# A change to a kernel

A Trainium2 kernel in raw Bass for eight cores. Each change is traced through the code before it is run; then its result is given, and at the end why.

## The inputs

From the reference program:

~~~python
kernel_name = 'mk_adaln_d1_jaxref_1024_7e81a6'
def setup_inputs(seed: int = 0):
    np.random.seed(seed)
    _w = jnp.asarray
    def _L0_attn_setup():
        import jax, jax.numpy as jnp
        import numpy as np
        K_HEADS = 16
        key = jax.random.key(seed)
        k1, k2 = jax.random.split(key)
        z = jax.random.normal(k1, (2, 2048, 1024), dtype=jnp.float32)
        W_qkv = jax.random.normal(k2, (3072, 1024), dtype=jnp.float32) * (1.0 / np.sqrt(1024))
        return {'z': z, 'W_qkv': W_qkv}
    _L0_attn_in = _L0_attn_setup()
    def _L0_ffn_setup():
        import jax, jax.numpy as jnp
        import numpy as np
        HIDDEN = 1024
        INNER = 4096
        def _weight_quant(w):
            scale = 1.0 / jnp.clip(jnp.mean(jnp.abs(w)), 1e-05)
            wq = jnp.clip(jnp.round(w * scale), -1.0, 1.0) / scale
            return w + jax.lax.stop_gradient(wq - w)
        def _act_quant(x):
            scale = 127.0 / jnp.clip(jnp.max(jnp.abs(x), axis=-1, keepdims=True), 1e-05)
            xq = jnp.clip(jnp.round(x * scale), -128.0, 127.0) / scale
            return x + jax.lax.stop_gradient(xq - x)
        def _bitlinear(x, w):
            return jnp.einsum('bsi,oi->bso', _act_quant(x), _weight_quant(w))
        key = jax.random.key(seed)
        k0, k1, k2, k3 = jax.random.split(key, 4)
        x = jax.random.normal(k0, (4, 2048, HIDDEN), dtype=jnp.float32)
        w_gate = jax.random.normal(k1, (INNER, HIDDEN), dtype=jnp.float32) / np.sqrt(HIDDEN)
        w_up = jax.random.normal(k2, (INNER, HIDDEN), dtype=jnp.float32) / np.sqrt(HIDDEN)
        w_down = jax.random.normal(k3, (HIDDEN, INNER), dtype=jnp.float32) / np.sqrt(INNER)
        return {'x': x, 'w_gate': w_gate, 'w_up': w_up, 'w_down': w_down}
    _L0_ffn_in = _L0_ffn_setup()
    _L0_c = _w((lambda *s: np.random.randn(*s).astype(np.float32) * 0.05)(8, 1024))
    _L0_wmod = _w((lambda *s: np.random.randn(*s).astype(np.float32) * 0.05)(1024, 6 * 1024) * (1024 ** -0.5))
    _d = {
        "L0_attn_z": _L0_attn_in["z"],
        "L0_attn_W_qkv": _L0_attn_in["W_qkv"],
        "L0_ffn_w_gate": _L0_ffn_in["w_gate"],
        "L0_ffn_w_up": _L0_ffn_in["w_up"],
        "L0_ffn_w_down": _L0_ffn_in["w_down"],
        "L0_c": _L0_c,
        "L0_wmod": _L0_wmod,
    }
    _x0 = _d["L0_attn_z"]
    _d["L0_attn_z"] = jax.random.normal(jax.random.fold_in(jax.random.key(seed), 1), (8, 2048, 1024), dtype=_x0.dtype)
    del _x0
    return _d
~~~

## The kernel

This version passes the check below. Parts that the changes do not touch are left out, as marked.

~~~python
import numpy as np
import concourse.bass as bass
import concourse.mybir as mybir
from collections import defaultdict, deque, namedtuple
from concourse.bass_utils import run_bass_kernel_spmd
F32 = mybir.dt.float32
BF16 = mybir.dt.bfloat16
I32 = mybir.dt.int32
FP8 = mybir.dt.float8e4
AF = mybir.ActivationFunctionType
ALU = mybir.AluOpType
AX = mybir.AxisListType.X
D, T, NH, DH, NI = 1024, 2048, 16, 64, 4096
NP = NH // 2
NDB = D // 128
RND = 1.5 * 2.0 ** 23
EPS = 1e-5
ROOT = float(127 << 22)
INV_ROOT = float(0x5f3759df)
TOP = 320.0
BANK_GAP = 4
NPT = 8
LAST = 32 * 16
NV = 4
NSTG = 5
VP = 72
ON_POOL = (1, 2, 3)
ON_ACT = (range(8), range(8), range(8), (1, 3, 4, 5, 7))
AV_FIRST, AV_STEP = 4.0, 0.9
Job = namedtuple("Job", "kind a b c n cost bank use")
class Plan:
    def __init__(self):
        self.slots = []
        self.jobs = []
        self.jid = {}
        self.proj = defaultdict(list)
        self.av = defaultdict(list)
        self.div = defaultdict(list)
        self.add = defaultdict(list)
        self.x2 = defaultdict(list)
        self.ln = defaultdict(list)
        self.qn = defaultdict(list)
        self.loads = defaultdict(list)
        self.parts = defaultdict(list)
        self.use = {}
# ... lines 46 to 51 left out
    def bank(self, b):
        self.uses[b] += 1
        return b, self.uses[b]
    def job(self, kind, a, b, c, n, cost, bank):
        j = len(self.jobs)
        self.jobs.append(Job(kind, a, b, c, n, cost, *self.bank(bank)))
        self.jid[(kind, a, b, c)] = j
        if kind == "qk":
            self.sqi[(a, b, c)] = len(self.sqi)
        return j
    def make(self):
        order = [("qk", 0, 1, 0), ("v", 0, 0, 0), ("v", 0, 1, 0),
                 ("qk", 0, 1, 1), ("nm", 0, 1, 0), ("v", 0, 2, 0), ("v", 0, 3, 0),
                 ("qk", 0, 1, 2), ("nm", 0, 1, 1), ("v", 0, 4, 0), ("v", 0, 5, 0),
                 ("qk", 0, 1, 3), ("nm", 0, 1, 2), ("v", 0, 6, 0), ("nm", 0, 1, 3),
                 ("qk", 0, 0, 0), ("v", 0, 7, 0), ("nm", 0, 0, 0)]
        size = {"qk": (8, 1.0), "nm": (1, 1.0), "v": (16, 0.5), "sc": (1, 0.5)}
        ends = [0.0] * 4
        for j, o in enumerate(order):
            self.job(*o, *size[o[0]], j % 4)
            ends[j % 4] = 1e-3 * j
            self.proj[("P", (0, 0, 0, 1, 1, 1, 1, 2, 2, 2, 2, 3, 3, 3, 3, 3, 3, 3)[j])].append(
                (j, 0, self.jobs[j].n))
        ended = len(order)
        queue, st = deque(), {"cur": None, "at": 0, "due": 0.0, "ended": ended, "one": False,
                              "now": 0}
        scaled, meaned = set(), set()
        def put(kind, a, b, c, first=False):
            n, cost = size[kind]
            (queue.appendleft if first else queue.append)((kind, a, b, c, n, cost))
            st["due"] += n * cost
        def run(slot, budget):
            used = 0.0
            while used < budget:
                if st["cur"] is None:
                    if not queue:
                        return
                    if budget < 1e6 and st["now"] - min(ends[:2]) < BANK_GAP:
                        return
                    b = 1 if st["one"] or ends[1] < ends[0] else 0
                    st["cur"], st["at"] = self.job(*queue.popleft(), b), 0
                j = st["cur"]
                J = self.jobs[j]
                i0 = st["at"]
                while st["at"] < J.n and used < budget:
                    st["at"] += 1
                    used += J.cost
                    st["due"] -= J.cost
                self.proj[slot].append((j, i0, st["at"]))
                if st["at"] == J.n:
                    ends[J.bank] = st["now"] if budget < 1e6 else st["now"] + 1e-3 * st["ended"]
                    st["ended"] += 1
                    st["cur"] = None
                    if J.kind == "sc":
                        scaled.add(J.a)
        bg = deque()
        for m in range(2):
            bg.extend(("mean", m, k) for k in range(32))
        bg.append(("sum", 0, 0))
        bg.extend(("mod", 0, k) for k in range(24, 48))
        bg.append(("sum", 1, 0))
# ... lines 113 to 135 left out
        def tick(slot, step, start):
            quiet = step not in quiet_at
            for _ in range(len(later)):
                when, what, last = later.popleft()
                if when <= step and quiet and part(slot, *what):
                    bgs["under"] -= last
                else:
                    later.append((when, what, last))
            if start:
                bgs["credit"] += 1
                bgs["ahead"] = start
            if bgs["credit"] and bg and bgs["under"] < NSTG and not held[bgs["n"] % NSTG]:
                bgs["credit"] -= 1
                bgs["under"] += 1
                kind, m, k = bg.popleft()
                if kind in ("mean", "tern"):
                    b = bgs["n"] % NSTG
                    bgs["n"] += 1
                    held[b] = True
                    self.stg_uses[b] += 1
                    self.piece[(kind, m, k)] = (b, self.stg_uses[b])
                if kind != "sum":
                    self.loads[slot].append((kind, m, k))
                ps = {"mean": ["mean"], "tern": ["p1", "p2"], "mod": ["mod"],
                      "sum": ["sum", "scale"] if m != 1 else ["sum", "vb", "scale"]}[kind]
                for i, p in enumerate(ps):
                    later.append((step + bgs["ahead"] + 3 * i, (p, m, k), i == len(ps) - 1))
        def queue_group(c, q):
            if c + 1 == NP:
                todo = [(c, 0, n) for n in ((1, 2), (3,), (), ())[q]]
            elif q < 3:
                todo = [(c, 0, q + 1), (c + 1, 1, q)]
            else:
                todo = [(c + 1, 1, 3), (c + 1, 0, 0)]
            norm = None
            for t in todo:
                put("qk", *t)
                if norm:
                    put("nm", *norm)
                norm = t
            if c // 2 + 1 < NP // 2:
                put("v", c // 2 + 1, c % 2 * 4 + q, 0)
            if norm:
                put("nm", *norm)
        side, qside, ready, x2 = deque(), deque(), set(), set()
        def ln_stage(slot):
            g, name = side.popleft()
            if name in ("turn0", "turn1", "spread"):
                self.use[(name, g)] = self.bank(0)
            if name == "spread":
                ready.add(g)
            if name:
                self.ln[slot].append((g, name))
        def qn_stage(slot):
            g, name = qside.popleft()
            if name in ("maxT", "spread"):
                self.use[("q" + name, g)] = self.bank(1)
            if name:
                self.qn[slot].append((g, name))
        def norm2(g):
            w = []
            if g == 0:
                a = ([["load"]] + [w] * 9 +
                     [["stat0"], ["stat1"], ["root"], ["unit0", "mul0"], w, w, w, ["add0"], w,
                      ["unit1", "mul1"], w, w, ["max0"], ["size0", "add1"], w, ["round0"], w, w,
                      ["max1"], ["size1"], ["turn0"], ["alpha"], ["round1"], w, w, ["turn1"], w,
                      ["spread"]])
            else:
                a = ([["load"], w, w, ["stat0"], ["stat1"], ["root"], ["unit0"], ["mul0"], ["add0"],
                      ["unit1"], ["mul1"], ["max0"], ["size0", "add1"], w, ["round0"], ["max1"],
                      ["size1", "turn0"], ["alpha"], ["round1"], w, ["turn1"], w, ["spread"]])
            side.extend((g, names) for names in a)
        def ln_stages(slot):
            g, names = side.popleft()
            for name in names:
                side.appendleft((g, name))
                ln_stage(slot)
        def quant(g):
            qside.extend((g, n) for n in
                         ["comb", "", "maxT", "", "spread"] + ["q%d" % i for i in range(16)])
        avs = deque(range(LAST))
        step, began = 0, False
        while avs:
            s, slot = step, ("s", step)
            self.slots.append(slot)
            kt = s % 16
            if s < LAST:
                st["now"] = s
                if kt == 0:
                    run(("g", s), 1e9)
                    queue_group(s // 64, s // 16 % 4)
            while avs and avs[0] // 16 * 16 + AV_FIRST + AV_STEP * (avs[0] % 16) <= s and avs[0] <= s - 2:
                a = avs.popleft()
                self.av[slot].append(a)
                if a % 16 == 15:
                    g = a // 16
# ... lines 232 to 235 left out
                    self.add[at].append(g)
                    at = ("s", s + 5) if g < 31 else ("end",)
                    self.x2[at].append(("store", g))
                    if g + 2 < 32:
                        self.x2[("s", s + 8)].append(("load", g + 2))
            if s < LAST:
                run(slot, st["due"] / max(1, 13 - kt))
            if s >= 29 * 16 and 28 in x2 and not queue and st["cur"] is None:
                if not began:
                    began = True
                    st["one"] = True
                    norm2(0)
                if side:
                    ln_stages(slot)
# ... lines 250 to 260 left out
        def hook_a(slot, rate):
            for _ in range(rate):
                if side:
                    ln_stages(slot)
            if qside:
                qn_stage(slot)
            if bg or later:
                hooks[0] += 3
                bgs["credit"] += 1
                tick(slot, step + hooks[0], 4 if bg else None)
                run(slot, 1e9)
        norm2(1)
        for i in range(16):
            hook_a(("A", 0, i), 2)
        while side:
            ln_stages(("pre", 1))
        quant(0)
# ... lines 278 to 304 left out
    def __init__(self, eng):
        self.eng = eng
        self.seen = {}
    def wait_ge(self, sem, count):
        if self.seen.get(sem.name, 0) < count:
            self.eng.wait_ge(sem, count)
            self.seen[sem.name] = count
def build_nc():
    nc = bass.Bass("TRN2", target_bir_lowering=False)
    plan = Plan()
    def din(name, shape, dt=F32):
        return nc.dram_tensor(name, shape, dt, kind="ExternalInput").ap()
# ... lines 317 to 329 left out
    x2_d = nc.dram_tensor("x2d", [T, D], F32, kind="Internal").ap()
    row_d = nc.dram_tensor("rowd", [4, D], F32, kind="Internal").ap()
    td_d = nc.dram_tensor("td", [128, 32768], FP8, kind="Internal").ap()
    out_d = nc.dram_tensor("out", [T, D], F32, kind="ExternalOutput").ap()
    base = -(-nc.sbuf_base // 32) * 32
    KB = 1024
    def at(name, kb, shape, dt):
        return nc.alloc_sbuf_tensor_at(name, shape, dt, offset=base + int(kb * KB))[:]
# ... lines 338 to 379 left out
    PT = [at("PT%d" % i, o + 2 * i, [128, 1024], BF16) for i in range(NPT)]
# ... lines 381 to 415 left out
    psS = nc.alloc_psum_tensor("psS", [128, 2048], F32)[:]
    psV = nc.alloc_psum_tensor("psV", [128, 1024], F32)[:]
    psA, psD = psV[:, 0:512], psV[:, 512:1024]
    psO = psV.rearrange("p (h x) -> p h x", h=2)[:, :, 0:260].rearrange("p h (t e) -> p h t e", e=65)
    psP = nc.alloc_psum_tensor("psP", [128, 1024], F32)[:]
    psT = psP[:, 0:512].bitcast(BF16)
    def bankS(i):
        return psS[:, i * 512:(i + 1) * 512]
    def bankP(i):
        if i > 1:
            return (psA, psD)[i - 2]
        return psP[:, i * 512:(i + 1) * 512]
    def bc4(ap2):
        return ap2.unsqueeze(1).broadcast_to([128, 4, ap2.shape[1]])
    def bc3(ap2, rep):
        return ap2.unsqueeze(1).broadcast_to([128, rep, ap2.shape[1]])
    def half(hd):
        return slice(64 * hd, 64 * hd + 64)
# ... lines 434 to 450 left out
    pe_turn, pe_proj, pe_score, pe_av = sem("pe_turn"), sem("pe_proj"), sem("pe_score"), sem("pe_av")
# ... lines 452 to 455 left out
    act_sq, act_exp = sem("act_sq"), sem("act_exp")
# ... lines 457 to 465 left out
        sem("v_ty"), sem("v_gup"), sem("v_mab"), sem("v_comb"), sem("v_dg2"), sem("v_vq"), sem("v_ot"))
    own_g = sem("own_g")
    fills, x_normp, q_done, p1_done, xo_done = (
        sem("fills"), sem("x_normp"), sem("q_done"), sem("p1_done"), sem("xo_done"))
    aff, siz = sem("aff"), sem("siz")
    stg_free = [sem("stg_free%d" % i) for i in range(NSTG)]
    jobs, jid = plan.jobs, plan.jid
    def k_ready(c, n):
        J = jobs[jid[("qk", c, 1, n)]]
        return out[J.bank], J.use
    def v_ready(c, u):
        J = jobs[jid[("v", c // 2, u, 0)]]
        return out[J.bank], J.use
    def wm_slot(k):
        return k if k < 16 else k % 6
    def wm_count(k):
        return 16 * sum(wm_slot(i) == wm_slot(k) for i in range(k + 1))
    def wm_before(k):
        return max([i + 1 for i in range(k) if wm_slot(i) == wm_slot(k)], default=0)
    steps = plan.slots
    def tensor_program():
        pe, te = View(nc.tensor), nc.tensor
        def turn(n):
# ... lines 489 to 492 left out
            for db in range(8):
                b = db % 4
                if 8 * n + db >= 4:
                    p = 8 * n + db - 4
                    if p // 8 < 3 or p % 8 in ON_ACT[3]:
                        pe.wait_ge(act_turn, min(p, 24) + sum(i < p % 8 for i in ON_ACT[3]) * (p >= 24) + 1)
                    else:
                        pe.wait_ge(turn_v, sum(i not in ON_ACT[3] for i in range(p % 8)) + 1)
                for i in range(4):
                    t = n * 4 + i
# ... lines 503 to 505 left out
        def take(b, use):
            if use > 1:
                pe.wait_ge(out[b], use - 1)
        def proj(j, i0, i1):
            J = jobs[j]
# ... lines 511 to 545 left out
        def scores(s):
            g, kt = s // 16, s % 16
            c, q = g // 4, g % 4
            b = s % 2
            if s >= 2:
                pe.wait_ge(act_exp, s - 1)
            pe.wait_ge(*k_ready(c, kt // 4))
            pe.wait_ge(q_done, 4 * c + q + 1)
            for hd in range(2):
                ins = te.matmul(bankS(2 * b + hd), Kz[c % 2][hd][:, kt * 128:(kt + 1) * 128],
                                Qz[g % 3][hd], start=True, stop=True)
            ins.then_inc(pe_score, 1)
# ... lines 558 to 575 left out
        def norm2(g, stage):
            if stage[:4] == "turn":
                t = int(stage[4])
                take(*plan.use[(stage, g)])
                pe.wait_ge(ln_rnd, 2 * g + t + 1)
                for k in range(8):
                    ins = te.transpose(psT[:, k * 128:(k + 1) * 128],
                                       hb[:, k * 128:(k + 1) * 128], identb)
                ins.then_inc(pe_lnT, 1)
            elif stage == "spread":
                take(*plan.use[("spread", g)])
                pe.wait_ge(dg_done, g + 1)
                for k in range(2):
                    ins = te.matmul(bankP(0)[:, k * 128:(k + 1) * 128], onesf,
                                    dg1[:, k * 128:(k + 1) * 128], start=True, stop=True)
                ins.then_inc(pe_lnS, 1)
# ... lines 592 to 606 left out
        def between(slot):
            for g, stage in plan.ln[slot]:
                norm2(g, stage)
            for g, stage in plan.qn[slot]:
                quant(g, stage)
            for piece in plan.proj[slot]:
                proj(*piece)
# ... lines 614 to 686 left out
        for slot in steps:
# ... lines 688 to 713 left out
    def scalar_program():
        act, se = View(nc.scalar), nc.scalar
        def spread_out(x):
            var4 = bass.AP(bnm.tensor, 1, [[8, 128], [2, 4]])
            act.wait_ge(x_var, x + 1)
            se.activation(rstd[:, 12 * x:12 * x + 4], var4, AF.Sqrt,
                          bias=cst[:, 0:1]).then_inc(x_sd, 1)
        def turned(n):
            for db in ON_ACT[n]:
                act.wait_ge(pe_turn, 8 * n + db + 1)
                act.wait_ge(avec_done, 1)
                se.activation(hA[:, db * T + n * 512:db * T + (n + 1) * 512], bankS(db % 4),
                              AF.Identity, scale=avec[:, db:db + 1],
                              bias=modv[:, db:db + 1]).then_inc(act_turn, 1)
        def squares(j):
            J = jobs[j]
            if J.kind == "qk":
                sq = plan.sqi[(J.a, J.b, J.c)]
                act.wait_ge(pe_proj, j + 1)
                if sq >= 2:
                    before = [k for k, i in plan.sqi.items() if i == sq - 2][0]
                    act.wait_ge(pe_proj, jid[("nm",) + before] + 1)
                se.activation(sqn[sq % 2], bankP(J.bank), AF.Square).then_inc(act_sq, 1)
        def squared(slot):
            for j, i0, i1 in plan.proj[slot]:
                if i1 == jobs[j].n:
                    squares(j)
        def norm2(g, stage):
            if stage[:4] == "turn" and g:
                t = int(stage[4])
                act.wait_ge(pe_lnT, 2 * g + t + 1)
                if g >= 2:
                    act.wait_ge(pe_up, 16 * (g - 2) + 16)
                se.activation(hq[g % 2].rearrange("p (c t) -> p c t", c=8)[:, :, t * 128:(t + 1) * 128],
                              psT.rearrange("p (c t) -> p c t", c=8), AF.Copy).then_inc(out[0], 1)
        def quant(g, stage):
            if stage[0] == "q":
                i = int(stage[1:])
                act.wait_ge(v_vq, 16 * g + i + 1)
                se.activation(vq[i % 2], vq[i % 2], AF.Identity, bias=cst[:, 1:2]).then_inc(act_off, 1)
                act.wait_ge(act_off, 16 * g + i + 1)
                se.activation(gq[g % 2][:, i * 1024:i * 1024 + 512], vq[i % 2], AF.Identity,
                              bias=cst[:, 2:3]).then_inc(act_gq, 1)
        def between(slot):
# ... lines 758 to 761 left out
            for kind, m, k in plan.parts[slot]:
                if kind == "p2" and (slot[0] != "s" or slot[1] >= LAST):
                    b, use = plan.piece[("tern", m, k)]
                    if m == 2 and k >= 2:
                        act.wait_ge(d_td[k % 2], 16 * (k // 2))
                    act.wait_ge(p1_done, plan.p1i[(m, k)] + 1)
                    dst = tdo[k % 2] if m == 2 else (tg, tu)[m][:, k * 1024:(k + 1) * 1024]
                    se.activation(dst, stg[b], AF.Identity, bias=cst[:, 2:3],
                                  saturate=False).then_inc(stg_free[b], 1)
        def gate_up(g):
            def size_of(i):
                act.wait_ge(v_gup, 16 * g + i + 1)
                se.activation(sg[i % 3], gup[g % 2][:, i * 512:(i + 1) * 512],
                              AF.Abs).then_inc(act_abs, 1)
            for i in range(16):
                act.wait_ge(v_ty, 16 * g + i + 1)
                se.activation(sg[i % 3], sg[i % 3], AF.Silu).then_inc(act_silu, 1)
                if i:
                    size_of(i - 1)
                between(("A", g, i))
            size_of(15)
        se.dma_start(out=cst, in_=cst_d).then_inc(d_const, 16)
        se.dma_start(out=ident, in_=identf_d).then_inc(d_const, 16)
        act.wait_ge(d_const, 32)
        act.wait_ge(d_c, 16)
        se.activation(cB, cB, AF.Silu).then_inc(silu_c, 1)
        spread_out(0)
        act.wait_ge(x_stat, 1)
        for i in range(4):
            se.activation(xin[i], xin[i], AF.Identity, scale=rstd[:, 4 + i:5 + i],
# ... lines 792 to 803 left out
        for slot in steps:
# ... lines 805 to 828 left out
    def vector_program():
        dve, ve = View(nc.vector), nc.vector
        own = [0]
        def then(ins):
            ins.then_inc(own_v, 1)
            own[0] += 1
        def wait_own():
            dve.wait_ge(own_v, own[0])
        def mod_dot(k):
            dve.wait_ge(d_wm[wm_slot(k)], wm_count(k))
            dve.wait_ge(silu_c, 1)
            dve.wait_ge(mod_done, k)
            ve.scalar_tensor_tensor(mjunk, wm[wm_slot(k)], 1.0, cB, ALU.mult, ALU.mult,
                                    accum_out=modv[:, k:k + 1]).then_inc(mod_done, 1)
# ... lines 843 to 874 left out
        def root_newton(y, v, t):
            then(ve.tensor_scalar(y.bitcast(I32), v.bitcast(I32), -0.5, INV_ROOT,
                                  ALU.mult, ALU.add))
            for _ in range(3):
                wait_own()
                then(ve.tensor_mul(t, y, y))
                wait_own()
                then(ve.scalar_tensor_tensor(t, t, -0.5, v, ALU.mult, ALU.mult))
                wait_own()
                then(ve.scalar_tensor_tensor(y, t, 1.5, y, ALU.add, ALU.mult))
        def take_out(j):
            J = jobs[j]
# ... lines 887 to 897 left out
                    dve.wait_ge(pe_score, behind + 1)
                dve.wait_ge(fills, 8)
                ve.tensor_copy(dst[0], bank[half(0), :])
                ve.tensor_copy(dst[1], bank[half(1), :]).then_inc(out[J.bank], 1)
            elif J.kind == "nm":
                c, w, n = J.a, J.b, J.c
                dve.wait_ge(pe_proj, j + 1)
                dve.wait_ge(q_done, sum(jobs[i].kind == "nm" and not jobs[i].b for i in range(j)))
                if w:
                    ve.reduce_max(nkm[:, n:n + 1], bank, axis=AX).then_inc(out[J.bank], 1)
                    if n == 3:
                        dve.wait_ge(out[J.bank], J.use)
                        then(ve.reduce_max(nkm[:, 4:5], nkm[:, 0:4], axis=AX))
# ... lines 911 to 915 left out
                                         ALU.mult).then_inc(km_done, 1)
                else:
                    ve.tensor_scalar(yrt.bitcast(I32), bank.bitcast(I32), 0.5, ROOT,
                                     ALU.mult, ALU.add).then_inc(out[J.bank], 1)
            elif J.kind == "v":
                p, u = J.a, J.b
                dve.wait_ge(pe_proj, j + 1)
                dve.wait_ge(fills, 8)
                for i in range(2):
                    c = 2 * p + i
                    if c >= NV:
                        dve.wait_ge(pe_av, (c - NV) * 64 + 64)
                    dst = Vt[c % NV][:, u * 4 * VP:(u + 1) * 4 * VP].rearrange(
                        "p (k h e) -> p k h e", k=2, h=2)[:, :, :, 0:64]
                    src = bank.rearrange("p (k j h e) -> p k j h e", k=2, j=2, h=2)[:, :, i, :, :]
                    ins = ve.tensor_copy(dst, src)
                ins.then_inc(out[J.bank], 1)
            else:
                ms = mstat[:, 4 * J.a:4 * J.a + 4]
                dve.wait_ge(pe_proj, j + 1)
                ve.tensor_scalar(ms[:, 0:1], bank[:, 0:1], 1.0 / (NI * D), 1e-5, ALU.mult,
                                 ALU.max).then_inc(out[J.bank], 1)
                dve.wait_ge(out[J.bank], J.use)
                ve.reciprocal(ms[:, 1:2], ms[:, 0:1]).then_inc(scale_done, 1)
        def taken_out(slot):
            for j, i0, i1 in plan.proj[slot]:
                if i1 == jobs[j].n:
                    take_out(j)
        def divide(g):
            dve.wait_ge(pe_av, 16 * g + 16)
            rd = Dc.rearrange("p (h t) -> p h t", h=2)
            then(ve.reciprocal(rd, psO[:, :, :, 64]))
            wait_own()
            dve.wait_ge(x2_done, g)
            ve.tensor_tensor(Rt.rearrange("p (t h e) -> p h t e", t=4, h=2), psO[:, :, :, 0:64],
                             rd.unsqueeze(3).broadcast_to([128, 2, 4, 64]),
                             ALU.mult).then_inc(div_done, 1)
        def norm2(g, stage):
            t = int(stage[-1]) if stage[-1].isdigit() else 0
            x = x2n[:, t * 1024:(t + 1) * 1024]
            bank = bankP(0)
            if stage[:4] == "stat":
                dve.wait_ge(d_x2n, 16 * (g + 1))
                ve.bn_stats(lnb[:, 12 * t:12 * t + 6], x[:, 0:512])
                then(ve.bn_stats(lnb[:, 12 * t + 6:12 * t + 12], x[:, 512:1024]))
                wait_own()
                then(ve.bn_aggr(lnm[:, 2 * t:2 * t + 2], lnb[:, 12 * t:12 * t + 12]))
            elif stage == "root":
                mean, var = (lnm.rearrange("p (t e) -> p t e", e=2)[:, :, i] for i in range(2))
                wait_own()
                dve.wait_ge(aff, 2 * g)
                then(ve.tensor_scalar(lnr[:, 4:6], var, EPS, None, ALU.add))
                wait_own()
                root_newton(lnr[:, 0:2], lnr[:, 4:6], lnr[:, 6:8])
                wait_own()
                ve.scalar_tensor_tensor(lnr[:, 2:4], mean, -1.0, lnr[:, 0:2], ALU.mult,
                                        ALU.mult).then_inc(ln_r, 1)
            elif stage[:3] == "max":
                m, f = m1[:, 2 * g + t:2 * g + t + 1], sc1[:, t:t + 1]
                dve.wait_ge(aff, 2 * g + t + 1)
                dve.wait_ge(siz, 2 * (g - 1) + t + 1 if g else 0)
                then(ve.reduce_max(m, x, axis=AX, apply_absolute_value=True))
                wait_own()
                then(ve.tensor_scalar(m, m, EPS, None, ALU.max))
                wait_own()
                then(ve.reciprocal(f, m))
                wait_own()
                ve.tensor_scalar(f, f, 127.0, None, ALU.mult).then_inc(ln_max, 1)
            elif stage[:5] == "round":
                dve.wait_ge(siz, 2 * g + t + 1)
                dve.wait_ge(pe_lnT, 2 * g + t)
                ve.tensor_scalar(hb, x, RND, None, ALU.subtract).then_inc(ln_rnd, 1)
            elif stage[:4] == "turn" and g == 0:
                dve.wait_ge(pe_lnT, t + 1)
                ve.tensor_copy(hq[0].rearrange("p (c t) -> p c t", c=8)[:, :, t * 128:(t + 1) * 128],
                               psT.rearrange("p (c t) -> p c t", c=8)).then_inc(out[0], 1)
            elif stage == "alpha":
                dve.wait_ge(ln_max, 2 * g + 2)
                dve.wait_ge(scale_done, 1)
                then(ve.tensor_scalar(sc1[:, 2:4], m1[:, 2 * g:2 * g + 2], mstat[:, 0:1], 1.0 / 127.0,
                                      ALU.mult, ALU.mult))
                wait_own()
                dve.wait_ge(pe_lnS, g)
                for k in range(2):
                    ins = ve.tensor_scalar(dg1[:, k * 128:(k + 1) * 128], ident, sc1[:, 2 + k:3 + k],
                                           None, ALU.mult)
                ins.then_inc(dg_done, 1)
            elif stage == "spread":
                dve.wait_ge(pe_lnS, g + 1)
                ve.tensor_copy(alB[g % 2], bank[:, 0:256]).then_inc(out[0], 1)
# ... lines 1006 to 1075 left out
        def between(slot):
            for g, stage in plan.ln[slot]:
                norm2(g, stage)
            for g, stage in plan.qn[slot]:
                quant(g, stage)
            background(slot)
            taken_out(slot)
# ... lines 1083 to 1087 left out
            def product(i):
                dve.wait_ge(act_silu, 16 * g + i + 1)
                dve.wait_ge(pe_up, 16 * g + i + 1)
                if i == 0 and g >= 2:
                    dve.wait_ge(pe_down, 16 * (g - 2) + 16)
                ve.tensor_tensor(gb[:, i * 512:(i + 1) * 512], sg[i % 3], bankS(2 + i % 2),
                                 ALU.mult).then_inc(v_gup, 1)
            def maximum(i):
                dve.wait_ge(act_abs, 16 * g + i + 1)
                if i == 0:
                    ve.tensor_copy(mab, sg[i % 3]).then_inc(v_mab, 1)
                else:
                    dve.wait_ge(v_mab, 16 * g + i)
                    ve.tensor_max(mab, mab, sg[i % 3]).then_inc(v_mab, 1)
# ... lines 1102 to 1137 left out
        dve.wait_ge(mod_done, 16)
        ve.tensor_scalar(avec, modv[:, 8:16], 1.0, None, ALU.add).then_inc(avec_done, 1)
        stats(1)
        stats(2)
# ... lines 1142 to 1144 left out
        for db in range(8):
            if db not in ON_ACT[3]:
                dve.wait_ge(pe_turn, 24 + db + 1)
                dve.wait_ge(avec_done, 1)
                ve.tensor_scalar(hA[:, db * T + 1536:db * T + 2048], bankS(db % 4),
                                 avec[:, db:db + 1], modv[:, db:db + 1], ALU.mult,
                                 ALU.add).then_inc(turn_v, 1)
        taken_out(("P", 2))
        taken_out(("P", 3))
# ... lines 1154 to 1158 left out
        for slot in steps:
# ... lines 1160 to 1182 left out
        down(7)
    def gpsimd_program():
        pool, ge = View(nc.gpsimd), nc.gpsimd
        rows = {"tern": 0, "own": 0, "q": 0, "x2": 0}
        def load_wqk(c):
            if c >= 2:
                pool.wait_ge(pe_proj, jid[("qk", c - 2, 0, 3)] + 1)
            ge.dma_start(out=wqk[c % 2], in_=wqk_d[c * 128:(c + 1) * 128, :]).then_inc(d_wqk[c % 2], 16)
        def load_wv(p):
            if p:
                pool.wait_ge(pe_proj, jid[("v", p - 1, 7, 0)] + 1)
            ge.dma_start(out=wv, in_=wv_d[p * 128:(p + 1) * 128, :]).then_inc(d_wv, 16)
        def shift_rows(slot):
            for j, i0, i1 in plan.proj[slot]:
                J = jobs[j]
                if J.kind == "nm" and not J.b and i1 == J.n:
                    c, n = J.a, J.c
                    col = nkm[:, 6 + c % 2:7 + c % 2]
                    qz = Qz[(4 * c + n) % 3]
                    pool.wait_ge(out[J.bank], J.use)
                    pool.wait_ge(km_done, c + 1)
                    pool.wait_ge(p1_done, rows["tern"])
                    pool.wait_ge(x2_done, rows["x2"])
                    pool.wait_ge(q_done, rows["q"])
                    ge.tensor_scalar(qz[0][64:65, :], yrt[64:65, :], col[64:65, :], TOP,
                                     ALU.mult, ALU.add).then_inc(own_g, 1)
                    rows["own"] += 1
                    pool.wait_ge(own_g, rows["own"])
                    ge.tensor_scalar(qz[1][0:1, :], yrt[0:1, :], col[0:1, :], TOP,
                                     ALU.mult, ALU.add).then_inc(q_done, 1)
                    rows["q"] += 1
        def add_residual(g):
# ... lines 1215 to 1223 left out
            pool.wait_ge(d_xr[b], 16 * (g // 2 + 1))
            ge.tensor_tensor(xr[b], xr[b], Rt, ALU.add).then_inc(x2_done, 1)
            rows["x2"] += 1
        def norm2(g, stage):
            t = int(stage[-1]) if stage[-1].isdigit() else 0
            x = x2n[:, t * 1024:(t + 1) * 1024]
            if stage[:4] == "unit":
                pool.wait_ge(ln_r, g + 1)
                pool.wait_ge(q_done, rows["q"])
                ge.tensor_scalar(x, x, lnr[:, t:t + 1], lnr[:, 2 + t:3 + t], ALU.mult,
                                 ALU.add).then_inc(own_g, 1)
                rows["own"] += 1
            elif stage[:3] == "mul":
                pool.wait_ge(own_g, rows["own"])
                pool.wait_ge(d_rowl[1], 16)
                ge.tensor_tensor(x, x, bB, ALU.mult).then_inc(own_g, 1)
                rows["own"] += 1
                mul_at[t] = rows["own"]
            elif stage[:3] == "add":
                pool.wait_ge(own_g, mul_at[t])
                pool.wait_ge(d_rowl[2], 16)
                ge.tensor_tensor(x, x, sB, ALU.add).then_inc(aff, 1)
            elif stage[:4] == "size":
                pool.wait_ge(ln_max, 2 * g + t + 1)
                ge.tensor_scalar(x, x, sc1[:, t:t + 1], RND, ALU.mult, ALU.add).then_inc(siz, 1)
        mul_at = {}
        def background(slot):
# ... lines 1251 to 1263 left out
        def between(slot):
            for g, stage in plan.ln[slot]:
                norm2(g, stage)
            background(slot)
            shift_rows(slot)
        def add_out(n):
            pool.wait_ge(v_ot, n + 1)
            pool.wait_ge(d_xo[n % 3], 16 * (n // 3 + 1))
            ge.tensor_tensor(xo[n % 3], xo[n % 3], ot[n % 2], ALU.add).then_inc(xo_done, 1)
# ... lines 1273 to 1287 left out
        for n in range(1, 4):
# ... lines 1289 to 1291 left out
            for i in range(4):
                xs = xin[n * 4 + i]
                ge.tensor_scalar(xs, xs, rstd[:, 12 * n + 4 + i:12 * n + 5 + i],
                                 rstd[:, 12 * n + 8 + i:12 * n + 9 + i], ALU.mult,
                                 ALU.add).then_inc(x_normp, 1)
        shift_rows(("P", 3))
        for slot in steps:
# ... lines 1299 to 1333 left out
    def sync_program():
        sp, sy = View(nc.sync), nc.sync
        def x_load(t):
            sy.dma_start(out=xin[t], in_=x_d[t * 128:(t + 1) * 128, :]).then_inc(d_x[t], 16)
        def mod_load(k):
            b = wm_slot(k)
            sp.wait_ge(mod_done, wm_before(k))
            sy.dma_start(out=wm[b], in_=wmod_d[k * 128:(k + 1) * 128, :]).then_inc(d_wm[b], 16)
        def block(dram, c, q):
            return bass.AP(dram.tensor, q * 512 * D + c * 128, [[D, 128], [128 * D, 4], [1, 128]])
        def store_row(k):
            sp.wait_ge(*((gav_done, 1), (vb_done, 1), (mod_done, 32), (gbv_done, 1))[k])
            src = (gav, bvec, modv[:, 24:32], gbv)[k]
            sy.dma_start(out=bass.AP(row_d.tensor, k * D, [[8, 128], [1, 8]]),
                         in_=src).then_inc(d_row[k], 16)
        def load_row(k):
            sp.wait_ge(d_row[k], 16)
            if k:
                sp.wait_ge(pe_proj, jid[("qk", 7, 0, 3)] + 1)
            sy.dma_start(out=rowB[k], in_=bass.AP(row_d.tensor, k * D, [[0, 128], [1, D]])).then_inc(
                d_rowl[k], 16)
        def load_xr(g):
            b = g % 2
            c, q = g // 4, g % 4
            sp.wait_ge(d_x2[b], 16 * (g // 2))
            sy.dma_start(out=xr[b].rearrange("p (t e) -> p t e", t=4),
                         in_=block(x_d, c, q)).then_inc(d_xr[b], 16)
        def store_x2(g):
            b = g % 2
            c, q = g // 4, g % 4
            sp.wait_ge(x2_done, g + 1)
            sy.dma_start(out=block(x2_d, c, q),
                         in_=xr[b].rearrange("p (t e) -> p t e", t=4)).then_inc(d_x2[b], 16)
        def residual(slot):
            for what, g in plan.x2[slot]:
                {"store": store_x2, "load": load_xr, "row": store_row, "rowload": load_row}[what](g)
        def norm2(g, stage):
            if stage == "load":
                last = 28 + g // 2
                sp.wait_ge(pe_proj, jid[("qk", 7, 0, 3)] + 1)
                if g == 0:
                    load_row(1)
                sp.wait_ge(d_x2[last % 2], 16 * (last // 2 + 1))
                if g:
                    sp.wait_ge(ln_rnd, 2 * g)
                src = bass.AP(x2_d.tensor, g * 256 * D, [[D, 128], [128 * D, 2], [1, D]])
                sy.dma_start(out=x2n.rearrange("p (t e) -> p t e", t=2), in_=src).then_inc(d_x2n, 16)
                if g == 0:
                    load_row(2)
                    load_row(3)
        def background(slot):
            for kind, m, k in plan.parts[slot]:
                if kind == "p2" and m == 2:
                    b, use = plan.piece[("tern", m, k)]
                    sp.wait_ge(stg_free[b], use)
                    sy.dma_start(out=td_d[:, k * 1024:(k + 1) * 1024],
                                 in_=tdo[k % 2]).then_inc(d_td[k % 2], 16)
            for kind, m, k in plan.loads[slot]:
                if kind == "mod":
                    mod_load(k)
                else:
                    b, use = plan.piece[(kind, m, k)]
                    sp.wait_ge(pe_turn, 32)
                    if b == 4:
                        sp.wait_ge(mod_done, 16)
                    if use > 1:
                        sp.wait_ge(stg_free[b], use - 1)
                    src = (wg_d, wu_d, wd_d)[m]
                    sy.dma_start(out=stg[b], in_=src[:, k * 1024:(k + 1) * 1024]).then_inc(d_stg[b], 16)
        def between(slot):
            for g, stage in plan.ln[slot]:
                norm2(g, stage)
            background(slot)
        def down_loads(n):
            g, dp = n // 4, n % 4
            for k in range(2):
                d = 2 * n + k
                b = d % 4
                if d >= 4:
                    sp.wait_ge(pe_down, 2 * (d - 3))
                if n == 0:
                    for i in range(NSTG):
                        sp.wait_ge(stg_free[i], plan.stg_uses[i])
                if g == 0:
                    for i in range(2):
                        sp.wait_ge(d_td[i], 16 * (2 * d + 2))
                d8 = 2 * dp + k
                sy.dma_start(out=dt8[b], in_=td_d[:, d8 * 4096:(d8 + 1) * 4096]).then_inc(d_dt[b], 16)
            b = n % 3
            sp.wait_ge(d_out[b], 16 * (n // 3))
            sy.dma_start(out=xo[b], in_=out_block(x2_d, n)).then_inc(d_xo[b], 16)
        def out_block(dram, n):
            g, dh, tt = n // 4, n // 2 % 2, n % 2
            return dram[g * 256 + tt * 128:g * 256 + (tt + 1) * 128, dh * 512:(dh + 1) * 512]
        def store(n):
            sp.wait_ge(xo_done, n + 1)
            sy.dma_start(out=out_block(out_d, n), in_=xo[n % 3]).then_inc(d_out[n % 3], 16)
        def down(g):
            for dp in range(4):
                n = 4 * g + dp
                if n + 1 < 32:
                    down_loads(n + 1)
                if n:
                    store(n - 1)
                for i in range(4 if g < 7 else 0):
                    between(("C", g, 4 * dp + i))
# ... lines 1440 to 1457 left out
        for slot in steps:
# ... lines 1459 to 1487 left out
def kernel(L0_attn_z, L0_attn_W_qkv, L0_ffn_w_gate, L0_ffn_w_up, L0_ffn_w_down,
# ... lines 1489 to 1492 left out
    B = z.shape[0]
    ac = np.ascontiguousarray
    W = np.asarray(L0_attn_W_qkv, f32).reshape(NP, 2, 3, DH, NDB, 128)
    W = W.transpose(2, 0, 5, 4, 1, 3).reshape(3, NP, 128, NDB, 128)
    wqk = ac(np.stack([W[0], W[1]], axis=2).reshape(NP * 128, 2048))
    wv = ac(W[2].reshape(4, 2, 128, NDB, 128).transpose(0, 2, 3, 1, 4).reshape(4 * 128, 2048))
    def ffn_in(w):
        return ac(np.asarray(w, f32).reshape(32, 128, NDB, 128).transpose(3, 0, 2, 1)
                  .reshape(128, 32768))
# ... lines 1502 to 1509 left out
    shared = {
# ... lines 1511 to 1514 left out
        "cst": np.tile(np.array([[EPS, RND, -RND, 0.0]], f32), (128, 1)),
# ... lines 1516 to 1529 left out
~~~

## The check

Each version is built for the chip and then run in the instruction-level simulator with its race detector on. The run must end, and the outputs must be finite and agree with the reference within bounds. A version can fail by a data race, a semaphore race, a deadlock, NaN or inf, wrong values, a read of memory that it has not written, or a refusal by the build. The simulator fills memory that was never written with NaN and refuses most reads of bytes that still belong to an earlier tile.

## Change 1, to the kernel above

~~~diff
--- before.py
+++ after.py
@@ -19,6 +19,7 @@
 INV_ROOT = float(0x5f3759df)
 TOP = 320.0
 BANK_GAP = 4
+SUM_GAP = 3
 NPT = 8
 LAST = 32 * 16
 NV = 4
@@ -66,44 +67,65 @@
                  ("qk", 0, 1, 3), ("nm", 0, 1, 2), ("v", 0, 6, 0), ("nm", 0, 1, 3),
                  ("qk", 0, 0, 0), ("v", 0, 7, 0), ("nm", 0, 0, 0)]
         size = {"qk": (8, 1.0), "nm": (1, 1.0), "v": (16, 0.5), "sc": (1, 0.5)}
-        ends = [0.0] * 4
         for j, o in enumerate(order):
             self.job(*o, *size[o[0]], j % 4)
-            ends[j % 4] = 1e-3 * j
             self.proj[("P", (0, 0, 0, 1, 1, 1, 1, 2, 2, 2, 2, 3, 3, 3, 3, 3, 3, 3)[j])].append(
                 (j, 0, self.jobs[j].n))
-        ended = len(order)
-        queue, st = deque(), {"cur": None, "at": 0, "due": 0.0, "ended": ended, "one": False,
-                              "now": 0}
-        scaled, meaned = set(), set()
+        queue, sums = deque(), deque()
+        st = {"cur": None, "at": 0, "due": 0.0, "one": False, "now": 0}
+        free_at = [0.0, 0.0]
+        scaled = set()
         def put(kind, a, b, c, first=False):
             n, cost = size[kind]
             (queue.appendleft if first else queue.append)((kind, a, b, c, n, cost))
             st["due"] += n * cost
-        def run(slot, budget):
+            if kind == "qk":
+                st["due"] += 1.0
+        def free_bank(force):
+            busy = None if st["cur"] is None else self.jobs[st["cur"]].bank
+            open_ = [b for b in ((1,) if st["one"] else (0, 1))
+                     if b != busy and (force or free_at[b] <= st["now"])]
+            return min(open_, key=lambda b: free_at[b]) if open_ else None
+        def ended(J):
+            free_at[J.bank] = st["now"] + (BANK_GAP if J.kind == "qk" else 2)
+            if J.kind == "qk":
+                sums.append((st["now"] + SUM_GAP, (J.a, J.b, J.c)))
+            if J.kind == "sc":
+                scaled.add(J.a)
+        def one(slot, force):
+            if sums and (force or sums[0][0] <= st["now"]):
+                b = free_bank(force)
+                if b is not None:
+                    j = self.job("nm", *sums.popleft()[1], 1, 1.0, b)
+                    self.proj[slot].append((j, 0, 1))
+                    ended(self.jobs[j])
+                    st["due"] -= 1.0
+                    return 1.0
+            if st["cur"] is None:
+                b = free_bank(force) if queue else None
+                if b is None:
+                    return 0.0
+                st["cur"], st["at"] = self.job(*queue.popleft(), b), 0
+            j = st["cur"]
+            J = self.jobs[j]
+            i = st["at"]
+            st["at"] += 1
+            st["due"] -= J.cost
+            if self.proj[slot] and self.proj[slot][-1][0] == j:
+                self.proj[slot][-1] = (j, self.proj[slot][-1][1], i + 1)
+            else:
+                self.proj[slot].append((j, i, i + 1))
+            if st["at"] == J.n:
+                st["cur"] = None
+                ended(J)
+            return J.cost
+        def run(slot, budget, force=False):
             used = 0.0
             while used < budget:
-                if st["cur"] is None:
-                    if not queue:
-                        return
-                    if budget < 1e6 and st["now"] - min(ends[:2]) < BANK_GAP:
-                        return
-                    b = 1 if st["one"] or ends[1] < ends[0] else 0
-                    st["cur"], st["at"] = self.job(*queue.popleft(), b), 0
-                j = st["cur"]
-                J = self.jobs[j]
-                i0 = st["at"]
-                while st["at"] < J.n and used < budget:
-                    st["at"] += 1
-                    used += J.cost
-                    st["due"] -= J.cost
-                self.proj[slot].append((j, i0, st["at"]))
-                if st["at"] == J.n:
-                    ends[J.bank] = st["now"] if budget < 1e6 else st["now"] + 1e-3 * st["ended"]
-                    st["ended"] += 1
-                    st["cur"] = None
-                    if J.kind == "sc":
-                        scaled.add(J.a)
+                did = one(slot, force)
+                if not did:
+                    return
+                used += did
         bg = deque()
         for m in range(2):
             bg.extend(("mean", m, k) for k in range(32))
@@ -167,16 +189,10 @@
                 todo = [(c, 0, q + 1), (c + 1, 1, q)]
             else:
                 todo = [(c + 1, 1, 3), (c + 1, 0, 0)]
-            norm = None
             for t in todo:
                 put("qk", *t)
-                if norm:
-                    put("nm", *norm)
-                norm = t
             if c // 2 + 1 < NP // 2:
                 put("v", c // 2 + 1, c % 2 * 4 + q, 0)
-            if norm:
-                put("nm", *norm)
         side, qside, ready, x2 = deque(), deque(), set(), set()
         def ln_stage(slot):
             g, name = side.popleft()
@@ -222,7 +238,8 @@
             if s < LAST:
                 st["now"] = s
                 if kt == 0:
-                    run(("g", s), 1e9)
+                    while ("nm", s // 64, 0, s // 16 % 4) not in self.jid:
+                        run(("g", s), 1.0, True)
                     queue_group(s // 64, s // 16 % 4)
             while avs and avs[0] // 16 * 16 + AV_FIRST + AV_STEP * (avs[0] % 16) <= s and avs[0] <= s - 2:
                 a = avs.popleft()
@@ -239,8 +256,8 @@
                     if g + 2 < 32:
                         self.x2[("s", s + 8)].append(("load", g + 2))
             if s < LAST:
-                run(slot, st["due"] / max(1, 13 - kt))
-            if s >= 29 * 16 and 28 in x2 and not queue and st["cur"] is None:
+                run(slot, min(max(st["due"] / max(1, 15 - kt), 1.0), 2.0))
+            if s >= 29 * 16 and 28 in x2 and not queue and not sums and st["cur"] is None:
                 if not began:
                     began = True
                     st["one"] = True
@@ -268,7 +285,7 @@
                 hooks[0] += 3
                 bgs["credit"] += 1
                 tick(slot, step + hooks[0], 4 if bg else None)
-                run(slot, 1e9)
+                run(slot, 1e9, True)
         norm2(1)
         for i in range(16):
             hook_a(("A", 0, i), 2)
~~~

### Trace

1. Hunks in order.
   - `SUM_GAP = 3` is a planner constant.
   - `ends`, `ended` and `meaned` go; `sums` and `free_at` (banks 0 and 1) arrive. `put` adds 1.0 to `due` per "qk".
   - `run` becomes `free_bank`, `ended`, `one` and `run`. These decide job numbers j, banks P0/P1, use counts and `plan.proj` pieces.
   - `queue_group` no longer queues "nm"; those jobs come from `sums`.
   - At kt 0 the forced run continues until the needed "nm" exists.
   - The step budget is now `min(max(due/max(1,15-kt),1.0),2.0)`.
   - The tail condition also asks `not sums`, and `hook_a` forces.
   - No engine program changes, so `pe_proj`, `out[0..3]`, `act_sq` and `q_done` keep their old waits.

2. Old numbering. The old `run` opened a job only when `st["cur"] is None`, and that included "nm". Each job's last piece was emitted before the next number was taken, so completion order equalled j order. The readers rely on that: `squares` has `act.wait_ge(pe_proj, j + 1)`, and `take_out` has `dve.wait_ge(pe_proj, j + 1)`. The increment is in `proj`, whose lines are left out. The printed waits only make sense with one increment per finished job.

3. New numbering. `one` tests `sums` before it looks at `st["cur"]`. `free_bank` merely excludes the bank of the open job. An "nm" can therefore be created while a "qk" or "v" is half done, and it then has the larger number and the earlier finish. Does this occur, or do the gaps prevent it? The first trips decide.

4. Prologue: `order` has 18 jobs, 0 to 17. At s=0, ("nm",0,0,0) is already in `jid`, so the forced loop is empty. `queue_group(0,0)` puts qk(0,0,1), qk(1,1,0) and v(1,0,0). `due` = 9+9+8 = 26, leaving aside any job queued by left-out background lines.
   - s=0: the budget is 26/15=1.73, so two pieces are issued. Job 18 = qk(0,0,1) is on bank 0.
   - s=1..3: two pieces each. Job 18 ends at s=3, `free_at[0]`=7, and `sums` gets (6,(0,0,1)). `due`=18.
   - s=4: the budget is 18/11. Job 19 = qk(1,1,0) is on bank 1, pieces 0,1.
   - s=5: pieces 2,3.
   - s=6: the sum is due, but bank 1 is busy and `free_at[0]`=7>6, so pieces 4,5 are issued. `due`=12.
   - s=7: the budget is 12/8=1.5. `free_at[0]`=7 now allows job 20 = nm(0,0,1) on bank 0, piece (20,0,1). Cost 1 < 1.5, so (19,6,7) follows.
   - s=8: the budget is 10/7. (19,7,8) finishes job 19.

5. Semaphore values on that trip. After job 18, `pe_proj` is 19. Job 20 finishes in slot 7 and makes it 20. Job 19 finishes in slot 8 and makes it 21. Readers of job 19 wait for 20, which is nm 20's completion; readers of job 20 wait for 21.

6. DVE consequence. `taken_out` of slot 7 reaches job 20 first and waits for 21, so it stalls until slot 8's last piece. A later `pe_proj` wait of 20 for job 19, if there is one, is covered by that. Is this a deadlock? The remaining piece of job 19 follows nm 20 on PE. The bank claim for job 19 was already made, and bank 0 is not claimed again until s=9 by v(1,0,0). Printed `scores` waits concern `act_exp`, K readiness for c=0 and an existing `q_done`. The printed lines show no cycle here. DVE is late but not wrong.

7. ACT consequence. `squared` skips nm 20 because `squares` acts only on "qk". For job 19 in slot 8 it waits `pe_proj` 20. `sqi` numbers: five in the prologue (0 to 4), (0,0,1) is 5, (1,1,0) is 6. The extra wait is therefore for the nm of sq 4, job 17, value 18. Neither wait needs job 19's last matmul, nor strictly its seventh. `se.activation(sqn[0], bankP(1), AF.Square)` may read P1 while PE still writes P1.

8. Could another ACT wait in slot 8 supply the order? The ACT slot loop is left out. The printed `pe_score` increment is attached to the second score matmul, which covers earlier PE work only. The printed waits in `squares` give no order against (19,7,8). The Trainium skill's PSUM page states that a TensorE write and a ScalarE access to one bank and quadrant at once raise a collision and give wrong data, so Tensor/Scalar accesses there need a guard by bank.

9. Middle trip: v(1,0,0) is job 21 on bank 0 from s=9. The budgets give three pieces each at s=9, 10 and 11. At s=12 `free_at[1]`=12 permits job 22 = nm(1,1,0) on bank 1, then one piece of job 21. Job 21 ends at s=14. The inversion recurs: `pe_proj` 22 comes from nm 22. DVE itself meets 23 first, so this v copy is covered.

10. Last trips: `load_wv` and `load_wqk` on the Pool queue wait `pe_proj` at `jid + 1` too. If an nm overtakes v(p-1,7,0), the `pe_proj` count that the wv reload waits for can be met before its last matmuls read wv. That is a second miscounted wait, later than step 7.

11. Other places. "nm" use numbers per bank stay sequential, because `free_bank` never shares the open job's bank, so `out[b]` counts remain consistent. `self.job("nm", a, b, c, 1, 1.0, b)` matches the signature. The kt-0 loop ends once the named nm is created; for group 1 it already exists from s=7. `pe_proj` is raised by PE alone in PE order, so the fault is a count naming the wrong job rather than unordered increments.

12. Weighing. The inversion at s=7 follows from the printed planner and needs only the standing one-per-job increment. It leaves ACT's Square of bank P1 unordered with PE's last writes of job 19. Wrong values could follow, and a DVE stall could lengthen, but the unordered PSUM access comes first. The forecast is a data race on P1 between Tensor and Scalar.

Verdict before the run: it fails with a data race (chance of passing: 5 in 100).

### Result

The version failed with a data race.

~~~text
PsumBankConflict: PSUM bank conflict (core 0): Activation READ(psP) and the earlier PE WRITE(psP) both use PSUM bank 7, partitions 0-31, and nothing orders them: the earlier instruction is PE instruction #376 and engine Activation is only synchronized with PE instructions through #367.
Prior Instruction I-620 :  PE Matmult out=[dt.float32@psP_set+512:[[1024, 128], [1, 512]]] in=[dt.bfloat16@hA_102_set+14336:[[16384, 128], [1, 512]], dt.bfloat16@wqk1_127_set+1920:[[2048, 128], [1, 128]]] start_tensor_calc=False stop_tensor_calc=True tile_size=(128, 128) tile_position=(0, 0)  update:S[pe_proj]++1
Current Instruction I-13340 : ACT Activation out=[dt.bfloat16@sqn0_137_set:[[512, 128], [1, 512]]] in=[dt.float32@psP_set+512:[[1024, 128], [1, 512]], 0, 1, 0] func=ActivationFunctionType.Square  update:S[act_sq]++1
~~~

## Trying a fix

Steps 5 to 8 found this fault: the race is on psP columns from 512, between the PE write #376 and the Square into `sqn0`, with Activation synchronized only through PE #367. A repair can make every `j + 1` and `jid` count, printed or left out, follow completion order.

~~~diff
--- before.py
+++ after.py
@@ -487,4 +487,11 @@
     aff, siz = sem("aff"), sem("siz")
     stg_free = [sem("stg_free%d" % i) for i in range(NSTG)]
+    finish = [j for pieces in plan.proj.values() for j, i0, i1 in pieces
+              if i1 == plan.jobs[j].n]
+    place = {j: r for r, j in enumerate(finish)}
+    plan.jobs = [plan.jobs[j] for j in finish]
+    plan.jid = {what: place[j] for what, j in plan.jid.items()}
+    for pieces in plan.proj.values():
+        pieces[:] = [(place[j], i0, i1) for j, i0, i1 in pieces]
     jobs, jid = plan.jobs, plan.jid
     def k_ready(c, n):
~~~

Jobs are renumbered by last piece, so `pe_proj` at `j + 1` names the right job in `squares`, `take_out`, `load_wv` and `load_wqk`. Banks and use counts travel with each `Job`, and the order of "qk" jobs behind `sqi` is unchanged. The renumbering relies on `plan.proj` holding its slots in PE order. The main risk is a left-out Pool or PE placement that relied on the old drain at kt 0 and now deadlocks. Chance of passing: 70 in 100.

The patched version passed the check.

The run confirms the cause as far as the check reaches; the patched version was not run on a chip. The renumbering cures the fault and gives up none of the planned interleaving. Since every printed reader in the engine programs takes `jobs`, `jid` and `plan.proj` after it, the waits in `take_out`, `load_wqk` and `load_wv` are mended too, though no run tested those alone. That `plan.proj` holds its slots in PE order rests partly on left-out lines. The feared deadlock did not show.

## Why change 1 failed

Where each finished job raises a semaphore by one, a wait on it names a place in the order in which the producing engine finishes jobs. A number given at creation covers its job only if it is not below that place. The rule comes from the code: `pe_proj` says how many jobs have finished, never which.

Before the change, `run` opened a job, the "nm" ones included, only when `st["cur"] is None`, and that protected `j + 1`.

A chip could be harmed: the Trainium skill's PSUM page says a TensorE write meeting a ScalarE access in one bank and quadrant raises an error and spoils data.

The trace in hindsight. The forecast was right, by the right cause. Steps 4, 5 and 7 decided it, and their counts hold when recounted.

Step 2's one increment per job rested on left-out lines of `proj`. The message's `update:S[pe_proj]++1` on a stop matmul supports it. Step 6's DVE wait for job 19 lies in left-out lines of `take_out` and stays unsettled. Step 8's doubt about other ACT waits is settled by "only synchronized with PE instructions through #367".

Step 10's miscounted wait for the reload of `wv` is conditional, and no run showed a fault there. The patched version renumbers that wait along with the rest, so the pass does not tell whether it would have struck.

To carry over. When a planner change lets one job start and finish inside another, recheck every semaphore wait whose count is a creation number such as `j + 1`. The count must be no lower than the job's place in the order in which the producing engine finishes jobs, unless another wait already orders the reader. A higher count only delays the reader, as for job 20 in step 6, provided that it closes no cycle.
